# A change to a kernel

A Trainium2 kernel in raw Bass. Each change is traced through the code before it is run; then its result is given, and at the end why.

## The inputs

From the reference program:

~~~python
kernel_name = 'mk_gnn_ffn_d1_gnn_r8_443c77'
~~~

The reference program's inputs, by name, type and shape:

~~~text
x: float32 [6250, 256]
src: int32 [100000]
dst: int32 [100000]
L0_gnn_W: float32 [256, 256]
L0_gnn_a_src: float32 [8, 32]
L0_gnn_a_dst: float32 [8, 32]
L0_gnn_bias: float32 [256]
L0_ffn_W1: float32 [256, 1024]
L0_ffn_b1: float32 [1024]
L0_ffn_Wg: float32 [1024, 8]
L0_ffn_bg: float32 [8]
L0_ffn_Wd: float32 [8, 1024, 256]
L0_ffn_bd: float32 [8, 256]
~~~

## The kernel

This version passes the check below. Parts that the changes do not touch are left out, as marked.

~~~python
from contextlib import ExitStack
import numpy as np
import concourse.bass as bass
from concourse import mybir
F32 = mybir.dt.float32
BF16 = mybir.dt.bfloat16
F32R = mybir.dt.float32r
I32 = mybir.dt.int32
ALU = mybir.AluOpType
ACT = mybir.ActivationFunctionType
AX = mybir.AxisListType
P = 128
NODES, EDGES, F = 6250, 100000, 256
HEADS, CH = 8, 32
HID, EXPERTS = 1024, 8
SLOPE, EPS = 0.2, 1e-5
NODE_TILES = -(-NODES // P)
GROUP = 4
GROUPS = -(-NODE_TILES // GROUP)
TILES = GROUPS * GROUP
# ... lines 21 to 23 left out
BATCH = 8
# ... lines 25 to 27 left out
RING = 4
BANKS = 4
PARTS = 3
PAIR_COLS = -(-(BATCHES + 3) * BATCH // P)
PAIR_PAD = PAIR_COLS * P
ROW = HEADS + F
# ... lines 34 to 38 left out
KF, KH = F // P, HID // P
SORTED_TILES = (NODES + EXPERTS * (P - 1)) // P
SORTED = SORTED_TILES * P
SPREAD = 40.0
HUGE = 3e38
GUARD = 1e-16 * float(np.exp(-SPREAD))
class Steps:
    def __init__(self, eng, sem):
        self.eng, self.sem, self.n = eng, sem, 0
    def then(self, ins):
        self.n += 1
        ins.then_inc(self.sem, 1)
        self.eng.wait_ge(self.sem, self.n)
def build(nc, x, src, dst, W, a_src, a_dst, bias, W1, b1, Wg, bg, Wd, bd, out):
    ctx = ExitStack()
    with ctx:
        def dram(name, shape, dt=F32):
            return nc.dram_tensor(name, shape, dt, kind="Internal").ap()
        def sb(name, shape, dt=F32):
            return ctx.enter_context(nc.sbuf_tensor(name, shape, dt))
# ... lines 59 to 63 left out
        m.ident = sb("ident", [P, P])
# ... lines 65 to 67 left out
        m.stats = sb("stats", [P, TILES, 6])
        m.mean = sb("mean", [P, TILES])
        m.rstd = sb("rstd", [P, TILES])
        m.tmp = sb("tmp", [P, TILES])
        m.b1c = sb("b1c", [P, KH])
        m.eid = sb("eid", [1, SORTED_TILES], I32)
        with ExitStack() as records:
            m.big = records.enter_context(nc.sbuf_tensor("big", [P, TILES, REC], F32, side="right"))
            m.acc = m.big[:, :, 0:ROW]
            m.xres = m.big[:, :, ROW:ROW + F]
            with ExitStack() as edge:
                def esb(name, shape, dt=F32):
                    return edge.enter_context(nc.sbuf_tensor(name, shape, dt))
                m.idx_t = esb("idx_t", [P, PAIR_PAD], I32)
                m.rel_t = esb("rel_t", [P, PAIR_PAD])
                m.node_t = esb("node_t", [1, PAIR_PAD], I32)
                m.score_t = esb("score_t", [P, TILES, 2 * HEADS])
                m.score_s = esb("score_s", [P, PARTS, TILES, 2 * HEADS], BF16)
                m.wide = esb("wide", [1, 1], I32)
                pair_tables(nc, m, src, dst)
                project(nc, m, x, W, a_src, a_dst)
# ... lines 89 to 98 stand in the diff
def scope(nc):
    ctx = ExitStack()
    sem = lambda name: ctx.enter_context(nc.semaphore(name))
    sb = lambda name, shape, dt=F32: ctx.enter_context(nc.sbuf_tensor(name, shape, dt))
    ps = lambda name, shape=(P, 512): ctx.enter_context(nc.psum_tensor(name, list(shape), F32))
    return ctx, sem, sb, ps
def layer_stats(v, m, chain):
    with v.Fori(0, GROUPS) as g:
        for k in range(GROUP):
            t = g * GROUP + k
            last = v.bn_stats(m.stats[:, bass.ds(t, 1), :].squeeze(1), m.xres[:, bass.ds(t, 1), :].squeeze(1))
        last.then_inc(chain.sem, 1)
    chain.n += GROUPS
    v.wait_ge(chain.sem, chain.n)
    st = m.stats
    chain.then(v.tensor_tensor(m.mean[:, :], st[:, :, 1], st[:, :, 4], ALU.add))
    chain.then(v.tensor_tensor(m.tmp[:, :], st[:, :, 1], st[:, :, 4], ALU.subtract))
# ... lines 116 to 120 left out
def pair_tables(nc, m, src, dst):
    ctx, sem, sb, ps = scope(nc)
    with ctx:
# ... lines 124 to 140 left out
        first = sb("first", [P, PAIR_COLS])
# ... lines 142 to 147 left out
        s_iota, s_ident, s_chain = sem("iota_made"), sem("ident_made"), sem("dve_step")
# ... lines 149 to 151 left out
        block = ctx.enter_context(nc.Block())
        @block.sync
        def _(sp):
            sp.dma_start(m.src_d[0:EDGES].rearrange("(a b) -> a b", a=16), src.rearrange("(a b) -> a b", a=16)).then_inc(s_edges, 16)
            sp.dma_start(m.dst_d[0:EDGES].rearrange("(a b) -> a b", a=16), dst.rearrange("(a b) -> a b", a=16)).then_inc(s_edges, 16)
            n = (EDGE_TILES - 1) * P
            with nc.allow_non_contiguous_dma(reason="the last destination of every full edge tile"):
                sp.dma_start(last_i[0:1, :], dst[0:n].rearrange("(t e) -> t e", e=P)[:, P - 1:P].rearrange("t a -> a t")).then_inc(s_last, 16)
            sp.wait_ge(s_fill, 2)
            sp.dma_start(m.src_d[EDGES:].rearrange("(a b) -> a b", b=PADC), pad_src[:, :]).then_inc(s_pad, 16)
            sp.dma_start(m.dst_d[EDGES:].rearrange("(a b) -> a b", b=PADC), pad_dst[:, :]).then_inc(s_pad, 16)
        @block.gpsimd
        def _(g):
            g.memset(pad_src[:, :], 0).then_inc(s_fill, 1)
            g.memset(pad_dst[:, :], PAD_DST).then_inc(s_fill, 1)
            g.iota(iota_i[:, :], [[1, PAIR_PAD]], base=0, channel_multiplier=0).then_inc(s_iota, 1)
            g.iota(iop_i[:, :], [[0, 1]], base=0, channel_multiplier=1).then_inc(s_iota, 1)
            g.iota(pair_i[:, :], [[P, PAIR_COLS]], base=0, channel_multiplier=1).then_inc(s_iota, 1)
            g.wait_ge(s_edges, 32)
            g.wait_ge(s_pad, 32)
            g.wait_ge(s_tile, 1)
            for j in range(PAIR_COLS):
                for table, rows in ((m.src_d, src_p), (m.dst_d, dst_p)):
                    g.indirect_dma_start(out=rows[:, j, :], out_offset=None, in_=table.rearrange("(t e) -> t e", e=P),
                                         in_offset=bass.IndirectOffsetOnAxis(ap=tile_i[:, j:j + 1], axis=0)).then_inc(s_rows, 16)
        @block.vector
        def _(v):
# ... lines 179 to 188 left out
            v.tensor_scalar(m.ident[:, :], m.iota[:, 0:P], m.iota_p[:, 0:1], None, ALU.is_equal).then_inc(s_ident, 1)
# ... lines 190 to 200 left out
            v.tensor_tensor(tile_i[:, :], pair_f[:, :], first[:, :], ALU.subtract).then_inc(s_tile, 1)
# ... lines 202 to 212 left out
        def _(pe):
# ... lines 214 to 229 left out
def project(nc, m, x, W, a_src, a_dst):
    ctx, sem, sb, ps = scope(nc)
    with ctx:
# ... lines 233 to 248 left out
        s_chain, s_blk, s_wt, s_wa, s_wtc = sem("dve_step"), sem("a_ready"), sem("w_transposed"), sem("wa_done"), sem("wt_ready")
        s_var, s_sd = sem("variance_ready"), sem("deviation_ready")
# ... lines 251 to 253 left out
        block = ctx.enter_context(nc.Block())
        @block.sync
        def _(sp):
            sp.wait_ge(s_xz, 1)
            full = (NODE_TILES - 1)
            for t0 in range(0, full, 12):
                sp.dma_start(m.xres[:, t0:t0 + 12, :], x[t0 * P:(t0 + 12) * P, :].rearrange("(t p) c -> p t c", p=P)).then_inc(s_x, 16)
            sp.dma_start(m.xres[0:LAST, full, :], x[full * P:, :]).then_inc(s_x, 16)
            with sp.Fori(0, GROUPS) as g:
                sp.wait_ge(s_h, (g + 1) * GROUP)
                sp.dma_start(m.rows_d[bass.ds(g * GROUP * P, GROUP * P), :].rearrange("(t p) c -> p t c", p=P),
                             m.acc[:, bass.ds(g * GROUP, GROUP), :]).then_inc(s_rows, 16)
        @block.gpsimd
        def _(g):
            g.memset(m.xres[:, NODE_TILES - 1:, :], 0.0).then_inc(s_xz, 1)
        @block.scalar
        def _(a):
            a.dma_start(w[:, :, :], W.rearrange("(k p) c -> p k c", p=P)).then_inc(s_w, 16)
            for n, vec in enumerate((a_src, a_dst)):
                with nc.allow_non_contiguous_dma(reason="a vector over the partitions"):
                    a.dma_start(a_col[:, :, n:n + 1], vec.rearrange("h c -> (h c)").rearrange("(k p a) -> p k a", p=P, a=1)).then_inc(s_a, 16)
            a.wait_ge(s_var, 1)
            a.activation(m.rstd[:, :], m.rstd[:, :], ACT.Sqrt).then_inc(s_sd, 1)
            with a.Fori(0, GROUPS) as g:
                for k in range(GROUP):
                    a.wait_ge(s_t, g * GROUP + k + 1)
                    a.activation(xt[:, k, :], low[k][:, 0:F], ACT.Copy).then_inc(s_xt, 1)
        @block.vector
        def _(v):
# ... lines 283 to 301 left out
            v.sem_inc(s_var, 1)
            v.wait_ge(s_sd, 1)
            chain.then(v.reciprocal(m.rstd[:, :], m.rstd[:, :]))
            with v.Fori(0, GROUPS) as g:
                for k in range(GROUP):
                    t = g * GROUP + k
                    v.tensor_scalar(xn[:, k, :], m.xres[:, bass.ds(t, 1), :].squeeze(1), m.mean[:, bass.ds(t, 1)],
                                    m.rstd[:, bass.ds(t, 1)], ALU.subtract, ALU.mult).then_inc(s_xn, 1)
                for k in range(GROUP):
# ... lines 311 to 313 left out
                    v.tensor_copy(m.score_t[:, bass.ds(t, 1), 0:HEADS].squeeze(1), high[k][:, ROW:ROW + HEADS]).then_inc(s_h, 1)
# ... lines 315 to 332 left out
        def _(pe):
# ... lines 334 to 358 left out
def exact_bounds(nc, m):
    ctx, sem, sb, ps = scope(nc)
    with ctx:
# ... lines 362 to 371 left out
        block = ctx.enter_context(nc.Block())
        def when_wide(eng, engine):
            wide = nc.values_load_multi_w_load_instructions(m.wide[0:1, 0:1], engines=(engine,), min_val=0, max_val=1,
# ... lines 375 to 377 left out
        def _(g):
            with when_wide(g, mybir.EngineType.Pool):
                with g.Fori(0, PAIRS) as p:
                    g.wait_ge(s_i, p + 1)
                    g.nop(nofuse=True)
                    g.indirect_dma_start(out=row1[:, :], out_offset=None, in_=m.rows_d,
                                         in_offset=bass.IndirectOffsetOnAxis(ap=idx1[:, 0:1], axis=0)).then_inc(s_r, 16)
            g.nop(nofuse=True)
        @block.vector
        def _(v):
            with when_wide(v, mybir.EngineType.DVE):
                chain = Steps(v, s_b)
                chain.then(v.tensor_copy(best[:, :, :], m.acc[:, :, 0:HEADS]))
                with v.Fori(0, PAIRS) as p:
# ... lines 392 to 397 left out
                    for h in range(HEADS):
                        last = v.scalar_tensor_tensor(held[:, h, :], hot1[:, :], row1[:, h:h + 1], off1[:, :], ALU.mult, ALU.add)
# ... lines 400 to 416 left out
        def _(pe):
            with when_wide(pe, mybir.EngineType.PE):
                with pe.Fori(0, PAIRS) as p:
                    pe.wait_ge(s_held, p + 1)
                    for h in range(HEADS):
                        last = pe.transpose(bank[h // 4][:, (h % 4) * P:(h % 4 + 1) * P], held[:, h, :], m.ident[:, :])
                    last.then_inc(s_t, 1)
            pe.nop(nofuse=True)
def own_edges(nc, m):
    ctx, sem, sb, ps = scope(nc)
    with ctx:
        own = sb("own", [P, TILES, HEADS])
        rest_b = sb("rest_b", [P, TILES, 2 * HEADS])
        s_chain, s_own, s_ownx = sem("dve_step"), sem("own_ready"), sem("own_exp")
        block = ctx.enter_context(nc.Block())
        @block.scalar
        def _(a):
            a.wait_ge(s_own, 1)
            a.activation(m.acc[:, :, 0:HEADS], own[:, :, :], ACT.Exp).then_inc(s_ownx, 1)
        @block.vector
        def _(v):
# ... lines 438 to 447 left out
            v.tensor_tensor(own[:, :, :], own[:, :, :], shift, ALU.subtract).then_inc(s_own, 1)
            v.wait_ge(s_ownx, 1)
            hh = m.acc[:, :, HEADS:ROW].rearrange("p t (h c) -> p t h c", h=HEADS)
            chain.then(v.tensor_tensor(hh, hh, m.acc[:, :, 0:HEADS].unsqueeze(3).broadcast_to([P, TILES, HEADS, CH]), ALU.mult))
def gather_edges(nc, m):
    ctx, sem, sb, ps = scope(nc)
    with ctx:
        idx = sb("idx", [P, RING, BATCH], I32)
        rows = sb("rows", [P, RING, BATCH, ROW])
# ... lines 457 to 463 left out
        sums = [ps(f"sums{k}") for k in range(BANKS)]
# ... lines 465 to 467 left out
        s_sum, s_acc, s_step = sem("sums_ready"), sem("sums_added"), sem("dve_step")
        block = ctx.enter_context(nc.Block())
# ... lines 470 to 479 left out
        def _(sp):
            pass
        @block.gpsimd
        def _(g):
            def gather(b, r, n):
                h = r % RING
                g.wait_ge(s_idx, b + 1)
                g.nop(nofuse=True)
                for k in range(BATCH):
                    g.indirect_dma_start(out=rows[:, h, k, :], out_offset=None, in_=m.rows_d,
                                         in_offset=bass.IndirectOffsetOnAxis(ap=idx[:, h, k:k + 1], axis=0)).then_inc(s_rows[h], 16)
            all_batches(g, gather)
        @block.scalar
        def _(a):
            def give_idx(b, r):
                a.wait_ge(s_free, b + 1)
                a.activation(idx[:, r % RING, :], m.idx_t[:, bass.ds(b * BATCH, BATCH)], ACT.Copy).then_inc(s_idx, 1)
            def turned(b, r):
# ... lines 498 to 510 left out
            a.sem_inc(s_free, RING)
# ... lines 512 to 518 left out
        def _(v):
            def make_hot(b, r, ks=(0, BATCH)):
                n = ks[1] - ks[0]
                col = m.rel_t[:, bass.ds(b * BATCH + ks[0], n)]
                v.tensor_tensor(hot[:, r % 4, ks[0]:ks[1], :], m.iota[:, 0:P].unsqueeze(1).broadcast_to([P, n, P]),
                                col.unsqueeze(2).broadcast_to([P, n, P]), ALU.is_equal).then_inc(s_hot, 1)
            def add_sum(b, k, node):
# ... lines 526 to 529 left out
                v.tensor_tensor(a, a, sums[k % BANKS][:, 0:ROW], ALU.add).then_inc(s_acc, 1)
            def messages(b, r, q):
                h = r % 2
                v.tensor_tensor(msg[:, h, q:q + 2, HEADS:ROW].rearrange("p k (h c) -> p k h c", h=HEADS),
                                rows[:, r % RING, q:q + 2, HEADS:ROW].rearrange("p k (h c) -> p k h c", h=HEADS),
                                msg[:, h, q:q + 2, 0:HEADS].unsqueeze(3).broadcast_to([P, 2, HEADS, CH]), ALU.mult).then_inc(s_msg, 1)
            def batch(b, r, n, first=False):
# ... lines 537 to 541 left out
                v.tensor_tensor(zz, rows[:, r % RING, :, 0:HEADS], dst_z[:, r % 4, :, 0:HEADS], ALU.add).then_inc(s_step, 1)
# ... lines 543 to 545 left out
                v.scalar_tensor_tensor(zz, zz, SLOPE, zz, ALU.mult, ALU.max).then_inc(s_step, 1)
# ... lines 547 to 549 left out
                v.tensor_tensor(zz, zz, dst_z[:, r % 4, :, HEADS:], ALU.subtract).then_inc(s_z, 1)
# ... lines 551 to 567 left out
                v.sem_inc(s_free, 1)
                add_sum(b, 3, first4[3])
            v.sem_inc(s_acc, BANKS)
# ... lines 571 to 581 left out
        def _(pe):
# ... lines 583 to 595 left out
            def batch(b, r, n):
                node = node_tiles(mybir.EngineType.PE, (b + 1) * BATCH, BATCH)
                turn_hot(b + 2, r + 2)
                for k in range(BATCH):
                    if k % 2 == 0:
                        pe.wait_ge(s_msg, 4 * b + k // 2 + 1)
                    pe.wait_ge(s_acc, b * BATCH + k + 1)
                    pe.matmul(sums[k % BANKS][:, 0:ROW], hot[:, r % 4, k, :], msg[:, r % 2, k, :], start=True, stop=True).then_inc(s_sum, 1)
                    if k == 0:
                        pe.wait_ge(s_hott, b + 2)
                        pe.wait_ge(s_dz, b + 1)
                    if k < BATCH // 2:
                        dst_scores(b + 1, r + 1, node, 2 * k)
                        dst_scores(b + 1, r + 1, node, 2 * k + 1)
            turn_hot(0, 0, first=True)
            turn_hot(1, 1)
            node = node_tiles(mybir.EngineType.PE, 0, BATCH)
# ... lines 613 to 666 stand in the diff
        tot = sb("tot", [P, TILES, EXPERTS])
        run = [sb(f"run{k}", [P, TILES, EXPERTS]) for k in range(2)]
        seen = sb("seen", [P, TILES])
        valid = sb("valid", [P, TILES])
        tok_i = sb("tok_i", [P, TILES], I32)
        upper = sb("upper", [P, P])
        thr = sb("thr", [P, NODE_TILES])
        need = sb("need", [P, EXPERTS, NODE_TILES])
        ntile = sb("ntile", [P, EXPERTS])
        cum = [sb(f"cum{k}", [P, EXPERTS]) for k in range(2)]
        base = sb("base", [P, EXPERTS])
        ends = sb("ends", [1, SORTED_TILES, EXPERTS])
        eid_f = sb("eid_f", [1, SORTED_TILES])
        pos_f = sb("pos_f", [P, TILES])
        zeros = sb("zeros", [P, SREC])
        turned = [ps(f"turned{k}") for k in range(KF)]
        hid = [ps(f"hid{k}") for k in range(4)]
        gate = ps("gate")
        gate_t = ps("gate_t")
# ... lines 686 to 697 stand in the diff
            sp.dma_start(wg[:, :, :], Wg.rearrange("(k p) c -> p k c", p=P)).then_inc(s_wg, 16)
            sp.dma_start(bg_b[:, :], bg.partition_broadcast(P)).then_inc(s_wg, 16)
            sp.wait_ge(s_fill, 1)
            sp.dma_start(m.sorted_d.rearrange("(t p) c -> p t c", p=P),
# ... lines 702 to 711 stand in the diff
                n = P if t < NODE_TILES - 1 else LAST
                g.indirect_dma_start(out=m.sorted_d, out_offset=bass.IndirectOffsetOnAxis(ap=pos[0:n, t:t + 1], axis=0),
                                     in_=m.big[0:n, t, HEADS:REC], in_offset=None).then_inc(s_scat, 16)
            g.wait_ge(s_scat, 16 * NODE_TILES)
# ... lines 716 to 726 stand in the diff
        def _(v):
            chain = Steps(v, s_chain)
            def normal(to, t):
# ... lines 730 to 760 stand in the diff
            v.wait_ge(s_split, 2)
# ... lines 762 to 776 stand in the diff
            v.tensor_tensor(logit[:, :, :], logit[:, :, :], wide, ALU.subtract).then_inc(s_max, 1)
            v.wait_ge(s_exp, 1)
            chain.then(v.tensor_reduce(seen[:, :], logit[:, :, :], axis=AX.X, op=ALU.add))
            chain.then(v.reciprocal(seen[:, :], seen[:, :]))
            chain.then(v.tensor_tensor(logit[:, :, :], logit[:, :, :], wide, ALU.mult))
            chain.then(v.tensor_reduce(prob[:, :], logit[:, :, :], axis=AX.X, op=ALU.max))
            chain.then(v.tensor_tensor(logit[:, :, :], logit[:, :, :], prob[:, :].unsqueeze(2).broadcast_to([P, TILES, EXPERTS]), ALU.is_ge))
            v.wait_ge(s_tok, 1)
            v.tensor_copy(m.big[:, :, PROB:PROB + 1], prob[:, :].unsqueeze(2))
            chain.then(v.tensor_copy(m.big[:, :, TOKEN:TOKEN + 1].bitcast(I32), tok_i[:, :].unsqueeze(2)))
            chain.then(v.tensor_copy(valid[:, :], tok_i[:, :]))
            chain.then(v.tensor_scalar(valid[:, :], valid[:, :], float(NODES), None, ALU.is_lt))
            chain.then(v.memset(seen[:, :], 0.0))
            for e in range(EXPERTS):
                chain.then(v.tensor_tensor(onehot[:, :, e], logit[:, :, e], seen[:, :], ALU.is_gt))
                chain.then(v.tensor_tensor(seen[:, :], seen[:, :], logit[:, :, e], ALU.max))
            chain.then(v.tensor_scalar(upper[:, :], m.iota[:, 0:P], m.iota_p[:, 0:1], None, ALU.is_gt))
            v.tensor_tensor(onehot[:, :, :], onehot[:, :, :], valid[:, :].unsqueeze(2).broadcast_to([P, TILES, EXPERTS]), ALU.mult).then_inc(s_oh, 1)
# ... lines 795 to 819 left out
            chain.then(v.tensor_tensor(before[:, :, :], before[:, :, :], base[:, :].unsqueeze(1).broadcast_to([P, TILES, EXPERTS]), ALU.add))
            chain.then(v.tensor_tensor(before[:, :, :], before[:, :, :], onehot[:, :, :], ALU.mult))
            chain.then(v.tensor_reduce(pos_f[:, :], before[:, :, :], axis=AX.X, op=ALU.add))
            v.tensor_copy(pos[:, :], pos_f[:, :]).then_inc(s_pos, 1)
            chain.then(v.tensor_tensor(ends[:, :, :], m.iota[0:1, 0:SORTED_TILES].unsqueeze(2).broadcast_to([1, SORTED_TILES, EXPERTS]),
                                       cum[c][0:1, :].unsqueeze(1).broadcast_to([1, SORTED_TILES, EXPERTS]), ALU.is_ge))
            chain.then(v.tensor_reduce(eid_f[:, :], ends[:, :, :], axis=AX.X, op=ALU.add))
            chain.then(v.tensor_scalar(m.eid[:, :], eid_f[:, :], float(EXPERTS - 1), None, ALU.min))
        @block.tensor
        def _(pe):
            def turn_x(g):
                pe.wait_ge(s_xn, g + 1)
                for k in range(GROUP):
                    for f in range(KF):
                        last = pe.transpose(turned[f][:, k * P:(k + 1) * P], xn[:, k, f * P:(f + 1) * P], m.ident[:, :])
                last.then_inc(s_t, 1)
# ... lines 836 to 865 stand in the diff
            pe.matmul(turned[0][:, 0:TILES * EXPERTS], upper[:, :], oh, start=True, stop=True)
            pe.matmul(turned[1][:, 0:TILES * EXPERTS], m.ones[:, :], oh, start=True, stop=True).then_inc(s_cnt, 1)
def hidden_chunk(pe, m, bank, xh, xl, k):
    passes = [(w, x, f) for f in range(KF) for w, x in ((m.w1h, xh), (m.w1h, xl), (m.w1l, xh))]
    for n, (w, x, f) in enumerate(passes):
        done = pe.matmul(bank[:, :], w[:, f, k * P:(k + 1) * P], x[:, f, :], start=(n == 0), stop=(n == len(passes) - 1))
    return done
def experts(nc, m, Wd, bd, out):
    ctx, sem, sb, ps = scope(nc)
    with ctx:
        wdh = sb("wdh", [P, EXPERTS, KH, F], F32R)
        wdl = sb("wdl", [P, EXPERTS, KH, F], F32R)
        bd_b = sb("bd_b", [P, EXPERTS, F])
        rec = sb("rec", [P, 2, GROUP, SREC])
        wraw = rec[:, :, :, :].rearrange("p a b c -> p (a b c)")[:, 0:2 * KH * F].rearrange("p (a k c) -> p a k c", a=2, k=KH)
        xh = sb("xh3", [P, KF, GROUP * P], F32R)
        xl = sb("xl3", [P, KF, GROUP * P], F32R)
        hh = sb("hh", [P, 2, GROUP * P], F32R)
        hl = sb("hl", [P, 2, GROUP * P], F32R)
        hf = sb("hf", [P, 2, GROUP * P])
        res = sb("res", [P, 2, GROUP, F])
        turned = [ps(f"xturned{k}") for k in range(KF)]
        hid = [ps(f"xhid{k}") for k in range(2)]
# ... lines 889 to 891 left out
        s_hid, s_ht, s_hl = sem("hidden_done"), sem("gelu_done"), sem("gelu_low")
        s_y, s_biased, s_res, s_out = sem("y_done"), sem("y_biased"), sem("result_ready"), [sem(f"results_stored{k}") for k in range(2)]
        block = ctx.enter_context(nc.Block())
# ... lines 895 to 900 left out
        def _(sp):
            sp.dma_start(bd_b[:, :, :], bd.partition_broadcast(P)).then_inc(s_bd, 16)
            for e in range(EXPERTS):
                if e >= 2:
                    sp.wait_ge(s_wl, e - 1)
                sp.dma_start(wraw[:, e % 2, :, :], Wd[e].rearrange("(k p) c -> p k c", p=P)).then_inc(s_raw[e % 2], 16)
            sp.wait_ge(s_wl, EXPERTS)
            for h in range(2):
                sp.dma_start(rec[:, h, :, :], m.sorted_d[h * GROUP * P:(h + 1) * GROUP * P, :].rearrange("(t p) c -> p t c", p=P)).then_inc(s_rec[h], 16)
            with sp.Fori(1, SG) as i:
                for h in range(2):
                    sp.wait_ge(s_out[h], 16 * GROUP * i)
                    sp.dma_start(rec[:, h, :, :], m.sorted_d[bass.ds((2 * i + h) * GROUP * P, GROUP * P), :].rearrange("(t p) c -> p t c", p=P)).then_inc(s_rec[h], 16)
            for h in range(2):
                sp.wait_ge(s_out[h], 16 * GROUP * SG)
        @block.gpsimd
        def _(g):
            with g.Fori(0, SG) as i:
                for h in range(2):
                    for k in range(GROUP):
                        g.wait_ge(s_res, (2 * i + h) * GROUP + k + 1 + GROUP)
                        g.nop(nofuse=True)
                        g.indirect_dma_start(out=out, out_offset=bass.IndirectOffsetOnAxis(ap=rec[:, h, k, SREC - 1:].bitcast(I32), axis=0),
                                             in_=res[:, h, k, :], in_offset=None, bounds_check=NODES - 1, oob_is_err=False).then_inc(s_out[h], 16)
        @block.scalar
        def _(a):
            for e in range(EXPERTS):
                a.wait_ge(s_raw[e % 2], 16 * (e // 2 + 1))
                a.activation(wdh[:, e, :, :], wraw[:, e % 2, :, :], ACT.Copy).then_inc(s_wh, 1)
            with a.Fori(0, SG) as i:
                for h in range(2):
                    g = 2 * i + h
                    for k in range(KH):
                        a.wait_ge(s_hid, g * KH + k + 1)
                        a.wait_ge(s_hl, g * KH + k + 1)
                        a.activation(hh[:, k % 2, :], hid[k % 2][:, :], ACT.Gelu, bias=m.b1c[:, k:k + 1])
                        a.activation(hf[:, k % 2, :], hid[k % 2][:, :], ACT.Gelu, bias=m.b1c[:, k:k + 1]).then_inc(s_ht, 1)
        @block.vector
        def _(v):
            def split_x(g):
                v.wait_ge(s_t, g + 1)
                for f in range(KF):
                    last = v.tensor_copy(xh[:, f, :], turned[f][:, :])
                last.then_inc(s_xh, 1)
                v.wait_ge(s_xh, g + 1)
                for f in range(KF):
                    last = v.tensor_tensor(xl[:, f, :], turned[f][:, :], xh[:, f, :].bitcast(F32), ALU.subtract)
                last.then_inc(s_xt, 1)
            def group(g, h, last=False):
                expert = group_experts(mybir.EngineType.DVE, g)
                for k in range(KH):
                    v.wait_ge(s_ht, g * KH + k + 3)
                    v.tensor_tensor(hl[:, k % 2, :], hf[:, k % 2, :], hh[:, k % 2, :].bitcast(F32), ALU.subtract).then_inc(s_hl, 1)
                if not last:
                    split_x(g + 1)
                for k in range(GROUP):
                    v.wait_ge(s_y, g * GROUP + k + 1)
                    v.tensor_tensor(res[:, h, k, :], ybank[k][:, 0:F], bd_b[:, bass.ds(expert[k], 1), :].squeeze(1), ALU.add).then_inc(s_biased, 1)
                for k in range(GROUP):
                    v.wait_ge(s_biased, g * GROUP + k + 1)
                    v.scalar_tensor_tensor(res[:, h, k, :], res[:, h, k, :], rec[:, h, k, 2 * F:2 * F + 1],
                                           rec[:, h, k, F:2 * F], ALU.mult, ALU.add).then_inc(s_res, 1)
            v.wait_ge(s_bd, 16)
            for e in range(EXPERTS):
                v.wait_ge(s_wh, e + 1)
                v.tensor_tensor(wdl[:, e, :, :], wraw[:, e % 2, :, :], wdh[:, e, :, :].bitcast(F32), ALU.subtract).then_inc(s_wl, 1)
            v.sem_inc(s_hl, 2)
            split_x(0)
            with v.Fori(0, SG - 1) as i:
                for h in range(2):
                    group(2 * i + h, h)
            for h in range(2):
                group(2 * SG - 2 + h, h, last=(h == 1))
        @block.tensor
        def _(pe):
            def turn_x(g, h, i):
                pe.wait_ge(s_rec[h], 16 * (i + 1))
                for k in range(GROUP):
                    for f in range(KF):
                        last = pe.transpose(turned[f][:, k * P:(k + 1) * P], rec[:, h, k, f * P:(f + 1) * P], m.ident[:, :])
                last.then_inc(s_t, 1)
            def group(g, h, i, last=False):
                expert = group_experts(mybir.EngineType.PE, g)
                def down(k):
                    pe.wait_ge(s_hl, g * KH + k + 3)
                    for t in range(GROUP):
# ... lines 987 to 992 left out
                        done = pe.matmul(y, hl[:, k % 2, cols], high, start=False, stop=(k == KH - 1))
                        if k == KH - 1:
                            done.then_inc(s_y, 1)
                pe.wait_ge(s_xt, g + 1)
                for k in range(KH):
                    pe.wait_ge(s_ht, g * KH + k + 1)
                    hidden_chunk(pe, m, hid[k % 2], xh, xl, k).then_inc(s_hid, 1)
# ... lines 1000 to 1004 left out
            pe.sem_inc(s_ht, 2)
            pe.sem_inc(s_res, GROUP)
# ... lines 1007 to 1029 left out
~~~

## The check

Each version is built for the chip and then run in the instruction-level simulator with its race detector on. The run must end, and the outputs must be finite and agree with the reference within bounds. A version can fail by a data race, a semaphore race, a deadlock, NaN or inf, wrong values, a read of memory that it has not written, or a refusal by the build. The simulator fills memory that was never written with NaN and refuses most reads of bytes that still belong to an earlier tile.

## Change 1, to the kernel above

~~~diff
--- before.py
+++ after.py
@@ -89,10 +89,9 @@
                 exact_bounds(nc, m)
                 own_edges(nc, m)
                 gather_edges(nc, m)
-            finish_attention(nc, m, bias)
             m.w1h = sb("w1h", [P, KF, HID], F32R)
             m.w1l = sb("w1l", [P, KF, HID], F32R)
-            route(nc, m, W1, b1, Wg, bg)
+            route(nc, m, bias, W1, b1, Wg, bg)
         experts(nc, m, Wd, bd, out)
 class Shared:
     pass
@@ -613,54 +612,25 @@
             for k in range(BATCH):
                 dst_scores(0, 0, node, k)
             all_batches(pe, batch)
-def finish_attention(nc, m, bias):
+def route(nc, m, bias, W1, b1, Wg, bg):
     ctx, sem, sb, ps = scope(nc)
     with ctx:
         den = sb("den", [P, TILES, HEADS])
         bias_b = sb("bias_b", [P, F])
-        s_bias, s_chain, s_var, s_sd = sem("bias_loaded"), sem("dve_step"), sem("variance_ready"), sem("deviation_ready")
-        block = ctx.enter_context(nc.Block())
-        @block.sync
-        def _(sp):
-            sp.dma_start(bias_b[:, :], bias.partition_broadcast(P)).then_inc(s_bias, 16)
-        @block.scalar
-        def _(a):
-            a.wait_ge(s_var, 1)
-            a.activation(m.rstd[:, :], m.rstd[:, :], ACT.Sqrt).then_inc(s_sd, 1)
-        @block.vector
-        def _(v):
-            chain = Steps(v, s_chain)
-            a = m.acc[:, :, HEADS:ROW]
-            chain.then(v.tensor_scalar(den[:, :, :], m.acc[:, :, 0:HEADS], GUARD, None, ALU.add))
-            chain.then(v.reciprocal(den[:, :, :], den[:, :, :]))
-            ah = a.rearrange("p t (h c) -> p t h c", h=HEADS)
-            chain.then(v.tensor_tensor(ah, ah, den[:, :, :].unsqueeze(3).broadcast_to([P, TILES, HEADS, CH]), ALU.mult))
-            chain.then(v.tensor_tensor(m.xres[:, :, :], m.xres[:, :, :], a, ALU.add))
-            v.wait_ge(s_bias, 16)
-            chain.then(v.tensor_tensor(m.xres[:, :, :], m.xres[:, :, :], bias_b[:, :].unsqueeze(1).broadcast_to([P, TILES, F]), ALU.add))
-            layer_stats(v, m, chain)
-            v.sem_inc(s_var, 1)
-            v.wait_ge(s_sd, 1)
-            chain.then(v.reciprocal(m.rstd[:, :], m.rstd[:, :]))
-        @block.gpsimd
-        def _(g):
-            pass
-        @block.tensor
-        def _(pe):
-            pass
-def route(nc, m, W1, b1, Wg, bg):
-    ctx, sem, sb, ps = scope(nc)
-    with ctx:
         wg = sb("wg", [P, KH, EXPERTS])
+        wg_hl = sb("wg_hl", [P, KH, 2 * EXPERTS], F32R)
+        wg_h0 = sb("wg_h0", [P, KH, 2 * EXPERTS], F32R)
         bg_b = sb("bg_b", [P, EXPERTS])
         xn = sb("xn2", [P, GROUP, F])
         w1 = sb("w1", [P, KF, HID])
-        xh = sb("xh2", [P, KF, GROUP * P], F32R)
-        xl = sb("xl2", [P, KF, GROUP * P], F32R)
-        gate_s = sb("gate_s", [EXPERTS, GROUP * P])
+        xh = sb("xh2", [P, 2, KF, GROUP * P], F32R)
+        xl = sb("xl2", [P, 2, KF, GROUP * P], F32R)
+        gate_s = sb("gate_s", [2 * EXPERTS, GROUP * P])
         prob = sb("prob", [P, TILES])
         pos = sb("pos", [P, TILES], I32)
-        ht = sb("ht", [P, KH, GROUP * P])
+        hh = sb("hh2", [P, 4, GROUP * P], F32R)
+        hl = sb("hl2", [P, 4, GROUP * P], F32R)
+        hf = sb("hf2", [P, 2, GROUP * P])
         logit = sb("logit", [P, TILES, EXPERTS])
         onehot = sb("onehot", [P, TILES, EXPERTS])
         before = sb("before", [P, TILES, EXPERTS])
@@ -686,12 +656,17 @@
         s_w1, s_wg, s_zero, s_zeroed, s_tok = sem("w1_loaded"), sem("wg_loaded"), sem("zeros_made"), sem("sorted_zeroed"), sem("token_ids")
         s_xn, s_t, s_xt, s_hid, s_ht, s_gate, s_kept, s_gt, s_gback = (sem("xn_ready"), sem("xn_turned"), sem("xt_ready"), sem("hidden_done"),
             sem("gelu_done"), sem("gates_done"), sem("gates_kept"), sem("gates_out"), sem("gates_turned"))
+        s_bias, s_biased, s_lift, s_var, s_sd, s_hl = (sem("bias_loaded"), sem("bias_added"), sem("lift_step"), sem("variance_ready"),
+            sem("deviation_ready"), sem("gelu_low"))
         s_wsplit, s_split, s_fill = sem("w1_split"), sem("high_parts"), sem("fill_number")
+        s_recs, s_wg2 = sem("records_ready"), sem("wg_split")
+        LIFT = 8
         s_chain, s_max, s_exp, s_oh, s_cnt, s_pos, s_scat = (sem("dve_step"), sem("max_taken"), sem("exp_done"), sem("onehot_ready"),
             sem("counted"), sem("places_ready"), sem("tokens_sorted"))
         block = ctx.enter_context(nc.Block())
         @block.sync
         def _(sp):
+            sp.dma_start(bias_b[:, :], bias.partition_broadcast(P)).then_inc(s_bias, 16)
             sp.dma_start(w1[:, :, :], W1.rearrange("(k p) c -> p k c", p=P)).then_inc(s_w1, 16)
             with nc.allow_non_contiguous_dma(reason="a bias over the partitions"):
                 sp.dma_start(m.b1c[:, :], b1.rearrange("(k p) -> p k", p=P)).then_inc(s_w1, 16)
@@ -702,10 +677,23 @@
                          zeros[:, :].unsqueeze(1).broadcast_to([P, SORTED_TILES, SREC])).then_inc(s_zeroed, 16)
         @block.gpsimd
         def _(g):
+            g.wait_ge(s_bias, 16)
+            with g.Fori(0, GROUPS) as i:
+                xs = m.xres[:, bass.ds(i * GROUP, GROUP), :]
+                g.tensor_tensor(xs, xs, bias_b[:, :].unsqueeze(1).broadcast_to([P, GROUP, F]), ALU.add).then_inc(s_biased, 1)
             g.memset(zeros[:, :], 0.0).then_inc(s_zero, 1)
             g.wait_ge(s_zero, 1)
             g.memset(zeros[:, SREC - 1:].bitcast(I32), PAD_TOKEN).then_inc(s_fill, 1)
             g.iota(tok_i[:, :], [[P, TILES]], base=0, channel_multiplier=1).then_inc(s_tok, 1)
+            with g.Fori(0, GROUPS) as i:
+                g.wait_ge(s_lift, LIFT * i + LIFT)
+                ts = bass.ds(i * GROUP, GROUP)
+                to = m.acc[:, ts, HEADS:ROW]
+                wide = lambda c: c.unsqueeze(2).broadcast_to([P, GROUP, F])
+                g.tensor_tensor(to, m.xres[:, ts, :], wide(m.mean[:, ts]), ALU.subtract).then_inc(s_recs, 1)
+                g.wait_ge(s_recs, 2 * i + 1)
+                g.tensor_tensor(to, to, wide(m.rstd[:, ts]), ALU.mult).then_inc(s_recs, 1)
+            g.wait_ge(s_recs, 2 * GROUPS)
             g.wait_ge(s_zeroed, 16)
             g.wait_ge(s_pos, 1)
             for t in range(NODE_TILES):
@@ -716,11 +704,25 @@
             g.nop(nofuse=True)
         @block.scalar
         def _(a):
-            a.wait_ge(s_w1, 32)
-            with a.Fori(0, GROUPS) as g:
+            def deviation(g):
+                a.wait_ge(s_lift, LIFT * g + LIFT - 1)
+                c = m.rstd[:, bass.ds(g * GROUP, GROUP)]
+                a.activation(c, c, ACT.Sqrt).then_inc(s_sd, 1)
+            def group(g, lift=True):
                 for k in range(KH):
                     a.wait_ge(s_hid, g * KH + k + 1)
-                    a.activation(ht[:, k, :], hid[k % 4][:, :], ACT.Gelu, bias=m.b1c[:, k:k + 1]).then_inc(s_ht, 1)
+                    a.wait_ge(s_hl, g * KH + k + 1)
+                    a.activation(hh[:, k % 4, :], hid[k % 4][:, :], ACT.Gelu, bias=m.b1c[:, k:k + 1])
+                    a.activation(hf[:, k % 2, :], hid[k % 4][:, :], ACT.Gelu, bias=m.b1c[:, k:k + 1]).then_inc(s_ht, 1)
+                    if k == KH - 2 and lift:
+                        deviation(g + 2)
+            deviation(0)
+            deviation(1)
+            a.wait_ge(s_w1, 32)
+            with a.Fori(0, GROUPS - 2) as g:
+                group(g)
+            group(GROUPS - 2, lift=False)
+            group(GROUPS - 1, lift=False)
             a.wait_ge(s_max, 1)
             a.activation(logit[:, :, :], logit[:, :, :], ACT.Exp).then_inc(s_exp, 1)
         @block.vector
@@ -730,31 +732,80 @@
                 return v.tensor_scalar(to, m.xres[:, bass.ds(t, 1), :].squeeze(1),
                                        m.mean[:, bass.ds(t, 1)], m.rstd[:, bass.ds(t, 1)], ALU.subtract, ALU.mult)
             def normals(g):
+                v.wait_ge(s_lift, LIFT * g + LIFT)
                 for k in range(GROUP):
                     last = normal(xn[:, k, :], g * GROUP + k)
                 last.then_inc(s_xn, 1)
-                for k in range(GROUP):
-                    normal(m.acc[:, bass.ds(g * GROUP + k, 1), HEADS:ROW].squeeze(1), g * GROUP + k)
-            def split_x(g):
+            def lift(g, step):
+                ts = bass.ds(g * GROUP, GROUP)
+                sums = m.acc[:, ts, HEADS:ROW]
+                mean, tmp, rstd, st = m.mean[:, ts], m.tmp[:, ts], m.rstd[:, ts], m.stats
+                if step > 0:
+                    v.wait_ge(s_lift, LIFT * g + step)
+                if step == 0:
+                    by_head = sums.rearrange("p t (h c) -> p t h c", h=HEADS)
+                    last = v.tensor_tensor(by_head, by_head, den[:, ts, :].unsqueeze(3).broadcast_to([P, GROUP, HEADS, CH]), ALU.mult)
+                elif step == 1:
+                    v.wait_ge(s_biased, g + 1)
+                    last = v.tensor_tensor(m.xres[:, ts, :], m.xres[:, ts, :], sums, ALU.add)
+                elif step == 2:
+                    for k in range(GROUP):
+                        t = bass.ds(g * GROUP + k, 1)
+                        last = v.bn_stats(m.stats[:, t, :].squeeze(1), m.xres[:, t, :].squeeze(1))
+                elif step == 3:
+                    v.tensor_tensor(mean, st[:, ts, 1], st[:, ts, 4], ALU.add)
+                    v.tensor_tensor(tmp, st[:, ts, 1], st[:, ts, 4], ALU.subtract)
+                    last = v.tensor_tensor(rstd, st[:, ts, 2], st[:, ts, 5], ALU.add)
+                elif step == 4:
+                    v.tensor_tensor(tmp, tmp, tmp, ALU.mult)
+                    last = v.tensor_scalar(mean, mean, 0.5, None, ALU.mult)
+                elif step == 5:
+                    last = v.tensor_scalar(tmp, tmp, 0.25, EPS, ALU.mult, ALU.add)
+                elif step == 6:
+                    last = v.scalar_tensor_tensor(rstd, rstd, 1.0 / F, tmp, ALU.mult, ALU.add)
+                else:
+                    v.wait_ge(s_sd, g + 1)
+                    v.nop(nofuse=True)
+                    last = v.reciprocal(rstd, rstd)
+                last.then_inc(s_lift, 1)
+            def split_x(g, h):
                 v.wait_ge(s_t, g + 1)
                 for f in range(KF):
-                    v.tensor_copy(xh[:, f, :], turned[f][:, :]).then_inc(s_split, 1)
+                    v.tensor_copy(xh[:, h, f, :], turned[f][:, :]).then_inc(s_split, 1)
                 v.wait_ge(s_split, 2 * g + 4)
                 for f in range(KF):
-                    last = v.tensor_tensor(xl[:, f, :], turned[f][:, :], xh[:, f, :].bitcast(F32), ALU.subtract)
+                    last = v.tensor_tensor(xl[:, h, f, :], turned[f][:, :], xh[:, h, f, :].bitcast(F32), ALU.subtract)
                 last.then_inc(s_xt, 1)
             def keep_gates(g):
                 v.wait_ge(s_gback, g + 1)
-                v.tensor_copy(logit[:, bass.ds(g * GROUP, GROUP), :], gate_t[:, 0:GROUP * EXPERTS].rearrange("p (t e) -> p t e", e=EXPERTS)).then_inc(s_kept, 1)
-            def group(g, first=False, last=False):
+                two = gate_t[:, 0:GROUP * 2 * EXPERTS].rearrange("p (t n e) -> p t n e", t=GROUP, n=2)
+                v.tensor_copy(logit[:, bass.ds(g * GROUP, GROUP), :], two[:, :, 0, :]).then_inc(s_kept, 1)
+                v.wait_ge(s_kept, 2 * g + 1)
+                lg = logit[:, bass.ds(g * GROUP, GROUP), :]
+                v.tensor_tensor(lg, lg, two[:, :, 1, :], ALU.add).then_inc(s_kept, 1)
+            def group(g, h, first=False, last=False, lifts=True):
                 if not last:
                     normals(g + 1)
-                if not first:
-                    keep_gates(g - 1)
-                if not last:
-                    split_x(g + 1)
+                for k in range(KH):
+                    v.wait_ge(s_ht, g * KH + k + 5)
+                    v.tensor_tensor(hl[:, k % 4, :], hf[:, k % 2, :], hh[:, k % 4, :].bitcast(F32), ALU.subtract).then_inc(s_hl, 1)
+                    if lifts and k < KH - 1:
+                        lift(g + 2, k)
+                    if k == 2 and not first:
+                        keep_gates(g - 1)
+                    if k == 5 and not last:
+                        split_x(g + 1, 1 - h)
+                if lifts:
+                    lift(g + 2, LIFT - 1)
                 v.wait_ge(s_gate, g + 1)
-                v.tensor_copy(gate_s[:, :], gate[0:EXPERTS, :]).then_inc(s_gt, 1)
+                v.tensor_copy(gate_s[:, :], gate[0:2 * EXPERTS, :]).then_inc(s_gt, 1)
+            chain.then(v.tensor_scalar(den[:, :, :], m.acc[:, :, 0:HEADS], GUARD, None, ALU.add))
+            chain.then(v.reciprocal(den[:, :, :], den[:, :, :]))
+            for step in range(LIFT):
+                lift(0, step)
+            for step in range(LIFT):
+                lift(1, step)
+            normals(0)
             v.wait_ge(s_w1, 32)
             for f in range(KF):
                 v.tensor_copy(m.w1h[:, f, :], w1[:, f, :]).then_inc(s_split, 1)
@@ -762,15 +813,21 @@
             for f in range(KF):
                 last = v.tensor_tensor(m.w1l[:, f, :], w1[:, f, :], m.w1h[:, f, :].bitcast(F32), ALU.subtract)
             last.then_inc(s_wsplit, 1)
-            normals(0)
-            split_x(0)
-            group(0, first=True)
-            with v.Fori(1, GROUPS - 1) as g:
-                group(g)
-            group(GROUPS - 1, last=True)
+            split_x(0, 0)
+            v.wait_ge(s_wg, 32)
+            chain.then(v.tensor_copy(wg_hl[:, :, 0:EXPERTS], wg[:, :, :]))
+            v.tensor_tensor(wg_hl[:, :, EXPERTS:], wg[:, :, :], wg_hl[:, :, 0:EXPERTS].bitcast(F32), ALU.subtract)
+            v.tensor_copy(wg_h0[:, :, 0:EXPERTS], wg_hl[:, :, 0:EXPERTS].bitcast(F32))
+            v.tensor_scalar(wg_h0[:, :, EXPERTS:], wg[:, :, :], 0.0, None, ALU.mult).then_inc(s_wg2, 1)
+            v.sem_inc(s_hl, 2)
+            group(0, 0, first=True)
+            with v.Fori(0, (GROUPS - 3) // 2) as i:
+                for h in (1, 0):
+                    group(2 * i + 2 - h, h)
+            group(GROUPS - 2, 1, lifts=False)
+            group(GROUPS - 1, 0, last=True, lifts=False)
             keep_gates(GROUPS - 1)
-            v.wait_ge(s_kept, GROUPS)
-            v.wait_ge(s_wg, 32)
+            v.wait_ge(s_kept, 2 * GROUPS)
             chain.then(v.tensor_tensor(logit[:, :, :], logit[:, :, :], bg_b[:, :].unsqueeze(1).broadcast_to([P, TILES, EXPERTS]), ALU.add))
             chain.then(v.tensor_reduce(seen[:, :], logit[:, :, :], axis=AX.X, op=ALU.max))
             wide = seen[:, :].unsqueeze(2).broadcast_to([P, TILES, EXPERTS])
@@ -836,30 +893,40 @@
             def turn_gates(g):
                 pe.wait_ge(s_gt, g + 1)
                 pe.nop(nofuse=True)
+                n = 2 * EXPERTS
                 for k in range(GROUP):
-                    last = pe.transpose(gate_t[:, k * EXPERTS:(k + 1) * EXPERTS], gate_s[:, k * P:(k + 1) * P], m.ident[0:EXPERTS, 0:EXPERTS])
+                    last = pe.transpose(gate_t[:, k * n:(k + 1) * n], gate_s[:, k * P:(k + 1) * P], m.ident[0:n, 0:n])
                 last.then_inc(s_gback, 1)
-            def group(g, first=False, last=False):
+            def add_gates(g, k):
+                pe.wait_ge(s_hl, g * KH + k + 3)
+                rows = gate[0:2 * EXPERTS, :]
+                pe.matmul(rows, wg_hl[:, k, :], hh[:, k % 4, :], start=(k == 0), stop=False)
+                done = pe.matmul(rows, wg_h0[:, k, :], hl[:, k % 4, :], start=False, stop=(k == KH - 1))
+                if k == KH - 1:
+                    done.then_inc(s_gate, 1)
+            def group(g, h, first=False, last=False):
                 pe.wait_ge(s_xt, g + 1)
                 for k in range(KH):
                     pe.wait_ge(s_ht, g * KH + k + 1)
-                    hidden_chunk(pe, m, hid[k % 4], xh, xl, k).then_inc(s_hid, 1)
+                    hidden_chunk(pe, m, hid[k % 4], xh[:, h], xl[:, h], k).then_inc(s_hid, 1)
                     if k == 1 and not first:
                         turn_gates(g - 1)
-                if not last:
-                    turn_x(g + 1)
-                for f in range(KH):
-                    pe.wait_ge(s_ht, g * KH + f + 5)
-                    done = pe.matmul(gate[0:EXPERTS, :], wg[:, f, :], ht[:, f, :], start=(f == 0), stop=(f == KH - 1))
-                done.then_inc(s_gate, 1)
+                    if k >= 2:
+                        add_gates(g, k - 2)
+                    if k == 5 and not last:
+                        turn_x(g + 1)
+                add_gates(g, KH - 2)
+                add_gates(g, KH - 1)
+            pe.wait_ge(s_wg2, 1)
             pe.wait_ge(s_wsplit, 1)
-            pe.wait_ge(s_wg, 32)
             pe.sem_inc(s_ht, 4)
             turn_x(0)
-            group(0, first=True)
-            with pe.Fori(1, GROUPS - 1) as g:
-                group(g)
-            group(GROUPS - 1, last=True)
+            group(0, 0, first=True)
+            with pe.Fori(0, (GROUPS - 3) // 2) as i:
+                for h in (1, 0):
+                    group(2 * i + 2 - h, h)
+            group(GROUPS - 2, 1)
+            group(GROUPS - 1, 0, last=True)
             turn_gates(GROUPS - 1)
             pe.wait_ge(s_oh, 1)
             oh = onehot[:, :, :].rearrange("p t e -> p (t e)")
~~~

### Trace

1. Hunks in order.
- Top level: `finish_attention` goes, `route` takes `bias`; `m.w1h` and `m.w1l` are allocated directly after the edge scope.
- Buffers: `den`, `bias_b` move into `route`; new `wg_hl`, `wg_h0`, `hh2`, `hl2`, `hf2`; `xh2`, `xl2` gain a half index; `gate_s` has 16 rows; `ht` goes.
- Semaphores: new `s_bias`, `s_biased`, `s_lift`, `s_var`, `s_sd`, `s_hl`, `s_recs`, `s_wg2`; `LIFT = 8`.
- sync: the bias load. gpsimd: bias add per group, and records written to `m.acc` after `s_lift`.
- scalar: `deviation(g)` and two Gelu writes per chunk.
- vector: `lift` in 8 steps, `hl` subtractions, `split_x(g, h)`, a two-part `keep_gates`, a new prologue with the gate weight split.
- tensor: 16-row gates, `add_gates`, a new prologue with `s_wg2`.

2. Top level and space. NODE_TILES = 49, GROUPS = 13, TILES = 52, SORTED_TILES = 7266 // 128 = 56. Does the growth overflow SBUF? The new `hh`, `hl`, `hf` take 8192 + 8192 + 4096 = 20480 bytes per partition against 16384 for `ht`; `xh` and `xl` grow by 8192 together; `den`, `bias_b`, `wg_hl` and `wg_h0` add 3712. Growth is about 16 KB. The widths of `m.iota` and of REC stand in omitted lines, so the total is only an estimate: REC = 522 gives `big` 108576, `m.w1h` and `m.w1l` 16384, the scope about 73000 and shared tables about 7000, together near 205000 against about 212,800. No overflow shows.

3. Group loops. `v.Fori(0, (GROUPS - 3) // 2)` has i = 0..4. With h = 1, 0 the call is `group(2 * i + 2 - h, h)`: i = 0 gives 1 and 2, i = 2 gives 5 and 6, i = 4 gives 9 and 10. With 0, 11 and 12 around it, all 13 groups appear once with h = g % 2. PE has the same sequence. ACT runs 0..10 with `deviation(g + 2)` and then 11, 12 without; DVE lifts 2..12 in groups 0..10. The counts agree.

4. gpsimd bias and records. Can lift step 1 read unbiased rows? It waits `s_biased, g + 1`, and Pool raises that once per group after `s_bias` 16. For the records, `g.wait_ge(s_lift, LIFT * i + LIFT)` follows step 7 of group i, so step 1 has finished reading `sums`. The second in-place Pool instruction waits `s_recs, 2 * i + 1`. All operands are in SBUF, which Pool may access. Closed.

5. Lift chain. For g = 0, step 6 raises `s_lift` to 7. ACT `deviation(0)` waits 8*0 + 7 = 7, writes the square root and raises `s_sd` to 1; step 7 waits 7 and `s_sd` 1, then raises 8. For g = 1 the values are 15 and 16. `normals(0)` waits 8 and has it. So the vector queue reaches `normals(0)`, which raises `s_xn` to 1. The Trainium skill's PSUM page calls the ScalarE and VectorE queues strict FIFO, and every dependent step has a wait in addition.

6. Vector prologue after that: `v.wait_ge(s_w1, 32)`, the `m.w1h` copies, `v.wait_ge(s_split, 2)`, the `m.w1l` subtraction with `s_wsplit`, and then `split_x(0, 0)`. Its first line is `v.wait_ge(s_t, g + 1)`, so `s_t >= 1`. Only below it stand `v.wait_ge(s_wg, 32)`, the four instructions on `wg_hl` and `wg_h0`, and `.then_inc(s_wg2, 1)` on the last of them.

7. Who raises `s_t`? In `route` only PE's `turn_x`, with `last.then_inc(s_t, 1)` after the transposes. PE's prologue in order is `pe.wait_ge(s_wg2, 1)`, `pe.wait_ge(s_wsplit, 1)`, `pe.sem_inc(s_ht, 4)`, `turn_x(0)`. Can PE pass the first wait? `s_wg2` is raised in one place, the vector `tensor_scalar(wg_h0[:, :, EXPERTS:], ...)`, which stands after `split_x(0, 0)` on the vector queue.

8. The cycle with values: DVE stands at `s_t >= 1` with `s_t` = 0; PE stands at `s_wg2 >= 1` with `s_wg2` = 0. DVE's increment of `s_wg2` lies behind its own wait, and PE's increment of `s_t` lies behind its own. Is there a preset, as `v.sem_inc(s_hl, 2)` and `pe.sem_inc(s_ht, 4)` are for other counters? Neither `s_t` nor `s_wg2` has one in the printed lines, and both prologues are printed whole. In the old code PE waited `s_wg`, which the DMA raises without DVE, and DVE waited `s_wg` only at the end, so there was no such cycle. No engine can run a later instruction past a wait here: the TensorE reordering that the Trainium skill describes only pulls LDWEIGHTS ahead, and does not pass a semaphore wait.

9. Do the other engines break it? ACT has finished both deviations and stands in `group(0)` at `a.wait_ge(s_hid, 1)`, which PE must raise. Pool finishes the bias loop and records 0 and 1, then waits `s_lift >= 24`, which needs `lift(2, ...)` in DVE's `group(0)`. The sync queue only loads and zeroes. None of them touches `s_t` or `s_wg2`.

10. The remaining steady state, briefly. ACT chunk k needs `s_hl >= 8g + k + 1`, which with preset 2 means subtraction k - 2 is done, so `hf[k % 2]` is free. `hh[k % 4]` was last read by `add_gates` k - 4, issued before hidden chunk k, whose `s_hid` ACT waits for; the TensorE page says MATMULs complete in program order. `gate` is restarted at PE k = 2, after `turn_gates` has waited for `s_gt`. The bank count is 2 + 4 + 1 + 1 = 8. The gate algebra gives wh·hh + wl·hh + wh·hl. No fault there.

11. Could something fail earlier? Up to the stall, the operations include the lifts, the bias adds, the `w1` split and two groups of records. The orders of the lifts, the bias adds and the records closed in steps 4 and 5, the `w1` split has the waits listed in step 6, values are finite with EPS under the root, and PE has executed nothing. The DVE–PE cycle is certain on every schedule and is the first fault met. The forecast is that `route` never gets past its prologue and the run ends in a deadlock.

Verdict before the run: it deadlocks (chance of passing: 2 in 100).

### Result

The version deadlocked.

~~~text
DeadlockException: Deadlock detected!
simulate(): machine quiescent with 13 timeline(s) still parked — deadlock:
  Core 0: DVE waits for PE, PE waits for DVE.
  The program has branches, so an instruction said to be still to come may never run.
  Core 0: DVE is stuck at I-3807 (TensorCopy, kernel.py:774): xn_turned (Sem170) is 0 and must be >= 1. PE I-4601 (Matmult, kernel.py:891) would add 1, but comes 8 instructions after I-4592, where PE is stuck; 4 more instructions would add to it.
  Core 0: PE is stuck at I-4592 (EventSemaphore, just before kernel.py:891): wg_split (Sem188) is 0 and must be >= 1. DVE I-3817 (TensorScalarPtr, kernel.py:821) would add 1, but c
~~~

## Trying a fix

Steps 6 to 8 found it: `xn_turned` is `s_t`, 0 at DVE's I-3807, and `wg_split` is `s_wg2`, 0 at PE's I-4592; the message is cut inside PE's line. PE must turn group 0 before waiting `s_wg2`, which only `add_gates` needs; DVE's order can stay.

~~~diff
--- before.py
+++ after.py
@@ -918,8 +918,8 @@
                 add_gates(g, KH - 2)
                 add_gates(g, KH - 1)
-            pe.wait_ge(s_wg2, 1)
             pe.wait_ge(s_wsplit, 1)
             pe.sem_inc(s_ht, 4)
             turn_x(0)
+            pe.wait_ge(s_wg2, 1)
             group(0, 0, first=True)
             with pe.Fori(0, (GROUPS - 3) // 2) as i:
~~~

`turn_x(0)` now needs only `s_xn`, and `s_wsplit` rises before DVE's `split_x(0, 0)`, so DVE passes it and raises `s_wg2`. PE still holds that wait before `group(0, 0, first=True)`, hence before any read of `wg_hl` or `wg_h0`. No count or buffer changes. The risk is a race or a wrong value in the steady state, which has not yet run; its waits close on reading. Chance of passing: 85 in 100.

The patched version passed the check.

The run confirms that the deadlock is gone; the patched version was not run on a chip. The patch cures the fault and gives up no part of the change, since `s_wg2` still comes before `group(0, 0, first=True)`. "PE must turn group 0 before waiting `s_wg2`" is too strong: moving the vector engine's gate weight split above `split_x(0, 0)` is another place to mend. That order was not tried.

## Why change 1 failed

The rule comes from the code: two in-order queues hang when each has, behind its own unmet wait, an increment without which the other's wait cannot be met. Before the change the tensor prologue waited on `s_wg`, which a DMA raises without the vector engine, so these lines could not close a cycle. A chip would hang as well (not run); the Trainium skill's page on debugging hangs lists unsatisfiable semaphore waits as a cause.

The trace in hindsight. The forecast before the first run was right, and steps 6 to 8 decided it. Step 9 holds as well: the record loop follows the bias loop, `g.wait_ge(s_lift, LIFT * i + LIFT)` is met for i = 0 and 1, and the sync queue only loads and zeroes. Step 2's space total rested on left-out lines and an assumed REC = 522; since the failing build reached simulation, it was not refused for space. Steps 4, 5 and 10 are supported by the patched version's pass as far as the simulator checks.

To carry over. When a change adds or moves a wait on another engine's semaphore, list which of the waiting engine's own increments stand behind that wait, and check that the producer does not need one of them, directly or through a further engine, before it raises the semaphore.
